# A change to a kernel

A Trainium2 kernel in raw Bass. Each change is traced through the code before it is run; then its result is given, and at the end why.

## The inputs

The reference program's inputs, by name, type and shape:

~~~text
L0_attn_x: float32 [4, 512, 512]
L0_attn_Wq: float32 [512, 512]
L0_attn_bq: float32 [512]
L0_attn_Wk: float32 [512, 512]
L0_attn_bk: float32 [512]
L0_attn_Wv: float32 [512, 512]
L0_attn_bv: float32 [512]
L0_attn_Wo: float32 [512, 512]
L0_attn_bo: float32 [512]
L0_ffn_SU_ug: float32 [512]
L0_ffn_SU_dp: float32 [2048]
L0_ffn_Wscale_ug: float32 [4096]
L0_ffn_Wscale_dp: float32 [512]
L0_ffn_W_up: float32 [2048, 512]
L0_ffn_W_gate: float32 [2048, 512]
L0_ffn_W_down: float32 [512, 2048]
L0_c: float32 [4, 512]
L0_wmod: float32 [512, 3072]
~~~

## The kernel

This version passes the check below. Parts that the changes do not touch are left out, as marked.

~~~python
from contextlib import ExitStack
import numpy as np
import concourse.bass as bass
from concourse import mybir
F32 = mybir.dt.float32
F32R = mybir.dt.float32r
ALU = mybir.AluOpType
ACT = mybir.ActivationFunctionType
AX = mybir.AxisListType
P = 128
B = 4
T = 512
H = 512
NT = T // P
KB = H // P
# ... lines 16 to 18 left out
G = NH // HG
# ... lines 20 to 23 left out
EB = IB // NE
# ... lines 25 to 35 left out
def rope_tables():
    inv = (np.float32(1.0) / np.float32(ROPE_BASE) ** (np.arange(0, HS, 2, dtype=np.float32) / np.float32(HS)))
    ang = np.arange(T, dtype=np.float32)[None, :] * inv.astype(np.float32)[:, None]
    cos, sin = np.cos(ang), np.sin(ang)
    c = np.repeat(cos, 2, axis=0)
    s = np.stack([-sin, sin], axis=1).reshape(HS, T)
# ... lines 42 to 47 left out
def build_program(nc, a, stop=4):
    ctx = ExitStack()
    def sem(name):
        return ctx.enter_context(nc.semaphore(name))
    def dram(name, shape):
        return nc.dram_tensor(name, shape, F32, kind="Internal").ap()
    with ctx:
        out_gate_d = dram("out_gate_d", (B, H))
        attn_d = dram("attn_d", (B, G, P, T))
# ... lines 57 to 59 left out
        def keep(name, shape, dt=F32):
            return ctx.enter_context(nc.sbuf_tensor(name, shape, dt))
        ident = keep("ident", [P, P])
        had = keep("had", [P, P], F32R)
# ... lines 64 to 66 left out
        neg_half = keep("neg_half", [P, NT])
        bank = [ctx.enter_context(nc.psum_tensor(f"bank{i}", [P, 512], F32)) for i in range(8)]
        pair_w = [keep(f"pair_w_{part}", [P, KB, H], F32R) for part in ("hi", "lo")]
        pair_x = [keep(f"pair_x_{part}", [P, KB, T], F32R) for part in ("hi", "lo")]
# ... lines 71 to 76 left out
        pair_o = [nc.alloc_sbuf_tensor_at(f"pair_o_{part}", [P, KB, T], F32R, offset=arena_at + i * KB * T * 4)
                  for i, part in enumerate(("hi", "lo"))]
        gab = keep("gab", [P, 4, H])
        stage_attention(nc, a, sem, bank, dict(
            ident=ident, had=had, cols=cols, modc=modc, ffn_scale=ffn_scale, neg_half=neg_half,
            mod_acc=mod_acc, attn_d=attn_d, wd_d=wd_d, out_gate_d=out_gate_d, tile_a=tile_a, tile_b=tile_b,
            pair_w=pair_w, pair_x=pair_x, arena=arena, pair_o=pair_o, gab=gab, ga_d=ga_d, x1_d=x1_d))
        if stop >= 3:
            h2_hi = keep("h2_hi", [P, KB, B * T], F32R)
            h2_lo = keep("h2_lo", [P, KB, B * T], F32R)
# ... lines 87 to 89 left out
            tensors = dict(
                ident=ident, had=had, cols=cols, modc=modc, neg_half=neg_half, attn_d=attn_d, mod_acc=mod_acc,
                out_gate_d=out_gate_d, x1_d=x1_d, wd_d=wd_d, ffn_scale=ffn_scale, h2_hi=h2_hi, h2_lo=h2_lo,
# ... lines 93 to 95 left out
            stage_tail(nc, a, sem, bank, tensors)
# ... lines 97 to 101 left out
def stage_attention(nc, a, sem, bank, t):
    ctx = ExitStack()
    with ctx:
        def sb(name, shape, dt=F32):
            return ctx.enter_context(nc.sbuf_tensor(name, shape, dt))
        w_hi, w_lo = ([t["pair_w"][part]] + [sb(f"w{n}_{name}", [P, KB, H], F32R) for n in "kv"]
                      for part, name in enumerate(("hi", "lo")))
        rope = [sb(f"rope_{n}", [P, T]) for n in ("cos", "sin")]
        xt = t["tile_a"]
        stats = sb("stats", [P, NT, 6])
        mean_var = sb("mean_var", [P, NT, 2])
        var_eps = sb("var_eps", [P, NT])
        rstd = sb("rstd", [P, NT])
        ht_f = sb("ht_f", [P, 2, T])
        ht = (t["pair_x"], t["pair_o"])
        qk_raw = sb("qk_raw", [P, 2, T])
        qk_swap = sb("qk_swap", [P, 2, T])
        qk_rot = sb("qk_rot", [P, 2, 2, T])
        bv_wide = sb("bv_wide", [P, H])
        v_sb = t["arena"][:, 2 * NT:4 * NT, :].rearrange("p (i t) n -> p i t n", i=2)
        probs = sb("probs", [P, HG, T])
        probs_t = [sb(f"probs_t{pair}", [P, HG, 2 * (pair + 1), 2 * P]) for pair in range(2)]
        neg_max = sb("neg_max", [P, 2, U])
        row_sum = sb("row_sum", [P, 2, U])
        row_inv = sb("row_inv", [P, U])
        inv_wide = sb("inv_wide", [P, NT, HG, HS])
        inv_t = sb("inv_t", [P, T])
        attn_out = sb("attn_out", [P, 2, T])
        rows = sb("rows", [P, P])
        had_raw = sb("had_raw", [P, P])
        silu_c = sb("silu_c", [P, KB, HS])
        mod_w = t["tile_b"]
        wdn = sb("wdn", [P, 2, INTER])
# ... lines 135 to 141 left out
        s_bank, turn_bank, pr, vo = bank[0:HG], bank[HG:HG + 2], bank[6], bank[7]
        names = ("w_loaded0 w_loaded1 w_loaded2 head_loaded0 head_loaded1 tables_loaded w_split_hi w_split_lo v_split head_hi head_lo x_loaded stats_done aggr_done "
# ... lines 144 to 151 left out
                 "wd_loaded wd_stored butterfly act_passed dve_passed pool_passed")
# ... lines 153 to 228 left out
        def _(sp):
# ... lines 230 to 235 left out
            for i, table in enumerate(("cos", "sin")):
                sp.dma_start(rope[i][:], a[table]).then_inc(s["tables_loaded"], 16)
# ... lines 238 to 240 left out
            sp.dma_start(had_raw[:], a["had"]).then_inc(s["had_loaded"], 16)
# ... lines 242 to 265 left out
            for m in range(M):
# ... lines 267 to 300 left out
                if m % 3 == 2 and m < 3 * KB:
                    k = m // 3
                    sp.wait_ge(s["butterfly"], (k + 1) * FLIES)
# ... lines 304 to 318 left out
        def _(pe):
            def project(kind, m, lo, hi):
                w, b = "qkvo".index(kind), m // G
                cs = slice(m % G * P, (m % G + 1) * P)
# ... lines 323 to 327 left out
                if lo == 0:
                    if (kind, m) == ("q", 1):
                        pe.wait_ge(s["qk_free"], qk_freed("q", 0))
                    elif kind == "q" and m and m + 1 < M:
                        pe.wait_ge(s["v_free"], m + 2)
                    elif kind == "q" and m:
                        pe.wait_ge(s["qk_free"], qk_freed("k", m - 1))
                    elif (kind, m) == ("k", M - 1):
                        pe.wait_ge(s["o_free"], 1)
                    elif kind == "o" and m < 2:
                        pe.wait_ge(s["qk_free"], qk_freed("qk"[m], M - 1))
                    elif kind == "o" and m < 6:
                        pe.wait_ge(s["o_free"], m)
                    elif kind == "o":
                        pe.wait_ge(s["exp_done"], M * U)
                    elif kind == "k" and m:
                        pe.wait_ge(s["qk_free"], qk_freed("q", m))
                    elif (kind, m) == ("v", 1):
                        pe.wait_ge(s["qk_free"], qk_freed("k", 1))
                    elif (kind, m) == ("v", 3):
                        pe.wait_ge(s["v_free"], 2)
                    elif (kind, m) == ("v", 2):
                        pe.wait_ge(s["v_free"], 1)
                    elif kind == "v" and m:
# ... lines 352 to 354 left out
                    elif kind in "qk" and m == 0:
                        pe.wait_ge(s["head_lo"], w + 1)
                    elif kind in "qk" and m == 1:
                        pe.wait_ge(s["w_split_lo"], w + 1)
                    elif (kind, m) == ("v", 0):
                        pe.wait_ge(s["v_split"], 1)
                for i in range(lo, hi):
# ... lines 362 to 368 left out
                    lhs, rhs = (h[:, kb, cs], wt[:, kb, :]) if kind in "vo" else (wt[:, kb, cs], h[:, kb, :])
# ... lines 370 to 492 left out
        def _(act):
# ... lines 494 to 507 left out
            nc.scalar.activation(silu_c[:, :, 0:B], s_bank[0][:, R_C:R_N].rearrange("p (b k) -> p k b", b=B),
                                 ACT.Silu).then_inc(s["silu_done"], 1)
            nc.scalar.activation(inv_t[:, 0:NT], t["neg_half"][:], ACT.Exp)
# ... lines 511 to 550 left out
            def evac_turn(m, q):
                if (m, q) in NORM_AT:
                    evac_norm(*NORM_AT[m, q])
                elif (m, q) in MOD_AT:
# ... lines 555 to 612 left out
        def _(dve):
# ... lines 614 to 626 left out
            def norm_aggregate(b):
# ... lines 628 to 631 left out
                nc.vector.tensor_scalar(var_eps[:], mean_var[:, :, 1], EPS, None, ALU.add).then_inc(s["vareps_done"], 1)
# ... lines 633 to 657 left out
            def add_v_bias(n):
# ... lines 659 to 661 left out
                nc.vector.tensor_tensor(v_sb[:, n // NT % 2, n % NT, :], (vo if n in (0, 2) else pr)[:], bv_wide[:],
                                        ALU.add).then_inc(s["v_free"], 1)
# ... lines 664 to 673 left out
            def normalize_output(m):
# ... lines 675 to 678 left out
                elif m >= 2:
                    dve.wait_ge(s[f"attn_stored{m % 2}"], m // 2 * 16)
                nc.vector.tensor_tensor(attn_out[:, m % 2, :], vo[:], inv_t[:], ALU.mult).then_inc(s["vo_free"], 1)
            def add_mod(b):
                dve.wait_ge(s["turn_free"], turned("mod", b) + 2)
                dve.wait_ge(s["mod_added"], b + 1)
                nc.vector.tensor_tensor(t["mod_acc"][:], ht_f[:, 1, :], t["mod_acc"][:], ALU.add).then_inc(s["mod_added"], 1)
            def gates(part):
# ... lines 687 to 694 left out
                else:
                    dve.wait_ge(s["gate_chain"], 3)
                    nc.vector.scalar_tensor_tensor(out=sign, in0=sign, scalar=-1.0, in1=size,
                                                   op0=ALU.add, op1=ALU.mult).then_inc(s["gate_chain"], 1)
# ... lines 699 to 727 left out
            def add_output(i):
# ... lines 729 to 731 left out
                nc.vector.tensor_tensor(x, x, ht_f[:, i % 2, :], ALU.add).then_inc(s["o_added"], 1)
            nc.vector.memset(t["neg_half"][:], -0.5).then_inc(s["c_zero"], 1)
# ... lines 734 to 749 left out
            nc.vector.tensor_scalar(t["modc"][:, 1, :, :], scale, 1.0, None, ALU.add).then_inc(s["modc_done"], 1)
# ... lines 751 to 760 left out
            for which in range(2):
# ... lines 762 to 765 left out
                nc.vector.tensor_tensor(qk_rot[:, 0, which, :], qk_rot[:, 0, which, :], qk_swap[:, which, :],
                                        ALU.add).then_inc(s["rotated"], 1)
            split_lo(1)
            def constants():
                dve.wait_ge(s["had_loaded"], 16)
                nc.vector.tensor_copy(t["had"][:], had_raw[:])
# ... lines 772 to 889 left out
        def _(pool):
# ... lines 891 to 894 left out
            def power(b):
                pool.wait_ge(s["vareps_done"], b + 1)
                nc.gpsimd.tensor_tensor(rstd[:], var_eps[:], t["neg_half"][:], ALU.pow).then_inc(s["rstd_done"], 1)
# ... lines 898 to 903 left out
            def rope_add(m, which):
                pool.wait_ge(s["sin_done"], 2 * m + which + 1)
                pool.wait_ge(s["cos_done"], 2 * m + which + 1)
                nc.gpsimd.tensor_tensor(qk_rot[:, m % 2, which, :], qk_rot[:, m % 2, which, :], qk_swap[:, which, :],
                                        ALU.add).then_inc(s["rotated"], 1)
# ... lines 909 to 918 left out
            def add_bias(i):
# ... lines 920 to 923 left out
                nc.gpsimd.tensor_tensor(x, x, gab[:, 2 * (i // NT) + 1, :], ALU.add).then_inc(s["x_ready"], 1)
# ... lines 925 to 931 left out
            def fly(b, i):
# ... lines 933 to 935 left out
                else:
                    pool.wait_ge(s["butterfly"], b * FLIES + level * FLY_PIECES)
# ... lines 938 to 942 left out
                nc.gpsimd.tensor_tensor(w[:, ms, op, ns], v[:, ms, 0, ns], v[:, ms, 1, ns],
                                        (ALU.add, ALU.subtract)[op]).then_inc(s["butterfly"], 1)
# ... lines 945 to 975 left out
                    for kb in POOL_WO.get((m, q), ()):
                        split_wo_lo(kb)
                    for of, kb in POOL_OT.get((m, q), ()):
                        split_ot_lo(of, kb)
                    for i in POOL_X.get((m, q), ()):
                        add_bias(i)
            for h in range(HG):
                mask(M * U - HG + h)
            split_ot_lo(3, 2)
            for kb in range(KB):
                split_ot_lo(2, kb)
def weight_step(nc, t, wd_t, j, out):
    if j < 2 * EB:
        which, ib = divmod(j, EB)
        for kb in range(KB):
            ins = nc.tensor.transpose(out[:, kb * P:(kb + 1) * P], t["raw_ug"][:, which, ib, kb * P:(kb + 1) * P],
                                      t["ident"][:])
    elif j % 2 == 0:
        ib = j // 2 - EB
        for ht in range(KB):
            ins = nc.tensor.transpose(out[:, ht * P:(ht + 1) * P], t["raw_dn"][:, ht, ib * P:(ib + 1) * P], t["ident"][:])
    else:
        for i, part in enumerate(wd_t):
            ins = nc.tensor.matmul(out[:], t["had"][:], part, start=i == 0, stop=i == 1)
    return ins
def weight_parts(wd_t, slot, j):
    if j < 2 * EB:
        which, ib = divmod(j, EB)
        return [w[:, which, :, ib * P:(ib + 1) * P] for w in slot[0:2]]
    if j % 2 == 0:
        return wd_t
    return [w[:, j // 2 - EB, :] for w in slot[2:4]]
def weight_source(j, out):
    return out[:].rearrange("p (k n) -> p k n", k=KB) if j < 2 * EB else out[:]
def slice_rows(a, t):
    return (a["L0_ffn_W_up"].rearrange("(e i p) h -> e p i h", i=EB, p=P),
            a["L0_ffn_W_gate"].rearrange("(e i p) h -> e p i h", i=EB, p=P),
            t["wd_d"].rearrange("k p (e n) -> e p k n", n=EB * P))
def stage_tail(nc, a, sem, bank, t):
    ctx = ExitStack()
    with ctx:
        def sb(name, shape, dt=F32):
            return ctx.enter_context(nc.sbuf_tensor(name, shape, dt))
        wo_hi, wo_lo = t["pair_x"]
        ot_parts = {2: t["pair_o"], 3: t["pair_w"]}
        wd_t = [t["wd_t_hi"][:], nc.alloc_sbuf_tensor_at("wd_t_lo", [P, H], F32R, offset=t["mod_acc_at"])[:]]
        gab = t["gab"]
        act_f = sb("act_f", [P, 2, T])
        gated = act_f
        z_at = nc.sbuf_base
# ... lines 1026 to 1031 stand in the diff
        rstd = sb("rstd2", [P, B, NT])
        shift = sb("shift2", [P, B, NT])
        z = (z_even, t["arena"][:, 0:NT, :]) * 2
        z2 = (t["tile_b"][:], t["arena"][:, NT:2 * NT, :], t["tile_a"][:], t["arena"][:, NT:2 * NT, :])
        ACC_AT = (2, 3, 1, 0)
        def acc(b, tt):
            return t["arena"][:, ACC_AT[b] * NT + tt, :]
        def acc_of(b):
            return t["arena"][:, ACC_AT[b] * NT:(ACC_AT[b] + 1) * NT, :]
        slots = [t["slot0"], [w[:].rearrange("p a n -> p (a n)").rearrange("p (w k n) -> p w k n", w=2, k=KB)
                              for w in t["pair_w"]] + wdn1]
        act_hi, act_lo = (x[:].rearrange("p (a i) t -> p a i t", a=2) for x in t["pair_x"])
        out_gate, last_y = (gab[:, 2 * i:2 * i + 2, :] for i in range(2))
# ... lines 1045 to 1053 stand in the diff
            if n < 0:
                return bank[4 + i % 2], i - 2
            return bank[4 + n % 3], i - 3 if n > 2 else (i - 2, i - 2, -1)[n]
        names = ("x3_loaded gab_loaded x_ready o_psum o_free o_added "
                 "stats_done aggr_done vareps_done rstd_done shift_done normed tr_psum tr_free "
                 "x1_stored1 x1_stored2 x1_stored3 fly1 fly2 h_psum hi_done h_free "
                 "modc_psum modc_chain ug0_loaded dn0_loaded prep0_psum prep0_hi prep0_lo "
                 "ug_loaded dn_loaded turned prep_psum prep_hi prep_lo g_psum u_psum silu_done "
                 "act_done act_hi_done act_split y_psum acc_done og_loaded0 og_loaded1 x1_loaded0 x1_loaded1 "
                 "acc_gated acc_based out_done out_stored act_passed")
        s = {n: sem("c_" + n) for n in names.split()}
        block = ctx.enter_context(nc.Block())
        SB, CB = (slice(n * HS, n * HS + B) for n in (1, 2))
        BE = B * EB
        LAST = NE - 1
        fs = t["ffn_scale"]
        x_by_batch = a["L0_attn_x"].rearrange("b (t p) h -> b p t h", p=P)
        x1_by_batch = t["x1_d"].rearrange("b t p h -> b p t h")
        out_by_batch = a["out"].rearrange("b (t p) h -> b p t h", p=P)
        up_blocks, gate_blocks = (a[n].rearrange("(e j i) (k a c) -> e a i k j c", e=NE, i=SQ, k=KB, a=QD)
                                  for n in ("L0_ffn_W_up", "L0_ffn_W_gate"))
        down_blocks = t["wd_d"].rearrange("k (f i) (e g a c) -> e a g i k f c", i=SQ, e=NE, g=EB, a=QD)
        raw_ug = t["raw_ug"][:].rearrange("p w i n -> p w (i n)").rearrange("p w (k j c) -> p w k j c", k=KB, c=SQ)
        raw_dn = t["raw_dn"][:].rearrange("p k n -> p (k n)").rearrange("p (g k f c) -> p g k f c", g=EB, k=KB, c=SQ)
        JB = P // SQ
        def o_tile(i):
            return (i // NT - 2) * NT + i % NT
        def turn_source(j):
            if j < 2 * EB:
                which, ib = divmod(j, EB)
                return raw_ug[:, which, :, ib * JB:(ib + 1) * JB, :]
            return raw_dn[:, j // 2 - EB, :, :, :]
        def turn_number(e, j):
            return (e - 1) * 3 * EB + (j if j < 2 * EB else EB + j // 2)
        def is_turned(j):
            return j < 2 * EB or j % 2 == 0
        def step_source(e, j):
            if not is_turned(j):
                return prep_bank[:]
            out = turned[:, turn_number(e, j) % 2, :]
            return out.rearrange("p (k n) -> p k n", k=KB) if j < 2 * EB else out
        def steps_at(e, j):
            if e == LAST:
                return ()
            return ((), (), (0,), (1,), (2,), (3, 4), (5, 6), (7,))[j] if e == 0 else (j,)
        def order():
            for e in range(NE):
                for j in range(BE):
                    downs = []
                    if e == 0:
                        downs = {4: [0], 5: [1], 6: [2]}.get(j, [])
                    elif j % EB == 0:
# ... lines 1106 to 1131 left out
                if i == 14:
                    sp.wait_ge(s["prep0_psum"], 2 * EB)
                    load(1)
                sp.wait_ge(s["o_added"], o_tile(i) + 1)
                sp.dma_start(t["x1_d"][b, tt], x_home(t, b)[:, tt, :]).then_inc(s[f"x1_stored{b}"], 16)
            for b in range(2):
                sp.dma_start(out_gate[:, b, :], t["out_gate_d"][b].partition_broadcast(P)).then_inc(s[f"og_loaded{b}"], 16)
            for b in (2, 3):
                sp.wait_ge(s[f"x1_stored{b}"], 16 * NT)
            sp.wait_ge(s["prep0_psum"], WEIGHT_STEPS - 1)
            load_down(1)
            sp.wait_ge(s["h_psum"], 3 * KB)
            sp.dma_start(x1[0][:], x1_by_batch[0]).then_inc(s["x1_loaded0"], 16)
            for e in range(2, NE):
                sp.wait_ge(s["turned"], turn_number(e - 1, 2 * EB - 1) + 1)
                load(e)
                sp.wait_ge(s["turned"], turn_number(e, 0))
                load_down(e)
            sp.wait_ge(s["prep_lo"], LAST * WEIGHT_STEPS)
            sp.dma_start(x1[1][:], x1_by_batch[1]).then_inc(s["x1_loaded1"], 16)
            for b in range(1, B):
                sp.wait_ge(s["acc_based"], b * NT)
                if b + 1 < B:
                    sp.dma_start(x1[(b + 1) % 2][:], x1_by_batch[b + 1]).then_inc(s[f"x1_loaded{(b + 1) % 2}"], 16)
                sp.wait_ge(s["out_done"], b * NT)
                sp.dma_start(out_by_batch[b - 1], acc_of(b - 1)).then_inc(s["out_stored"], 16)
                if b + 1 < B:
                    sp.dma_start(out_gate[:, (b + 1) % 2, :], t["out_gate_d"][b + 1].partition_broadcast(P)).then_inc(
                        s[f"og_loaded{(b + 1) % 2}"], 16)
            for tt in range(NT):
                sp.wait_ge(s["out_done"], (B - 1) * NT + tt + 1)
                sp.dma_start(out_by_batch[B - 1][:, tt, :], acc(B - 1, tt)).then_inc(s["out_stored"], 16)
            sp.wait_ge(s["out_stored"], 16 * (B - 1 + NT))
        @block.tensor
        def _(pe):
            def output(i):
                b, tt = divmod(i, NT)
                hi, lo = ot_parts[b]
                ts = slice(tt * P, (tt + 1) * P)
                n = o_tile(i)
                if n >= 2:
                    pe.wait_ge(s["o_free"], n - 1)
                for kb in range(KB):
                    for part, (ot_, wo_) in enumerate(((hi, wo_hi), (lo, wo_hi), (hi, wo_lo))):
                        ins = nc.tensor.matmul(o_bank[n % 2][:], ot_[:, kb, ts], wo_[:, kb, :],
                                               start=kb == 0 and part == 0, stop=kb == KB - 1 and part == 2)
                ins.then_inc(s["o_psum"], 1)
            def transposes(b):
                for kb in range(KB):
# ... lines 1181 to 1187 stand in the diff
                            pe.wait_ge(s["normed"], b * NT + tt + 1)
                        ins = nc.tensor.transpose(t_bank[n % 2][:, tt * P:(tt + 1) * P],
# ... lines 1190 to 1210 stand in the diff
                        pe.wait_ge(s["prep0_lo"], j if j % 2 else j - 1)
                    if j >= 2 * EB:
                        pe.wait_ge(s["silu_done"], j - 2 * EB + 1)
                    weight_step(nc, t, wd_t, j, prep0_bank[j]).then_inc(s["prep0_psum"], 1)
            def up_gate(e, j):
                b, ib = divmod(j, EB)
                i = e * BE + j
                hi, lo = slots[e % 2][0:2]
                if e == 0 and ib == 0:
                    pe.wait_ge(s["h_free"], (b + 1) * KB)
                if e == 0 and j < EB:
                    pe.wait_ge(s["o_free"], 2 * NT - 1 + j)
                if (e, j) == (0, 0):
                    pe.wait_ge(s["prep0_lo"], 2 * EB)
                if e == 0 and EB <= j < 3 * EB:
                    pe.wait_ge(s["prep0_lo"], EB + j + 1)
                pe.wait_ge(s["act_done"], i + 1)
                for which, bk, done in ((1, g_bank, "g_psum"), (0, u_bank, "u_psum")):
                    for kb in range(KB):
                        for n, (w, h) in enumerate(((hi, t["h2_hi"]), (hi, t["h2_lo"]), (lo, t["h2_hi"]))):
                            ins = nc.tensor.matmul(bk[ib % 2][:], w[:, which, kb, ib * P:(ib + 1) * P],
                                                   h[:, kb, b * T:(b + 1) * T], start=kb == 0 and n == 0,
                                                   stop=kb == KB - 1 and n == 2)
                    ins.then_inc(s[done], 1)
            def down(n_):
                e, b = divmod(n_, B)
                half = b % 2
                hi, lo = slots[e % 2][2:4]
                pe.wait_ge(s["act_split"], n_ * EB + EB + 2)
                if e:
                    pe.wait_ge(s["prep_lo"], e * WEIGHT_STEPS)
                elif b == 0:
                    pe.wait_ge(s["h_free"], B * KB)
                for tt in range(NT):
                    ts = slice(tt * P, (tt + 1) * P)
                    out, last = y_place(n_ * NT + tt)
                    if last >= 0:
                        pe.wait_ge(s["acc_done"], last + 1)
                    for ib in range(EB):
                        for n, (x, w) in enumerate(((act_hi, hi), (act_lo, hi), (act_hi, lo))):
                            ins = nc.tensor.matmul(out[:], x[:, half, ib, ts], w[:, ib, :],
                                                   start=ib == 0 and n == 0, stop=ib == EB - 1 and n == 2)
                    ins.then_inc(s["y_psum"], 1)
            def prep(e, j):
                if is_turned(j):
                    return
                pe.wait_ge(s["prep_lo"], (e - 1) * WEIGHT_STEPS + j)
                weight_step(nc, t, wd_t, j, prep_bank).then_inc(s["prep_psum"], 1)
            for out, rs in zip(modc_bank, (SB, CB)):
                for kb in range(KB):
                    ins = nc.tensor.transpose(out[:, kb * B:(kb + 1) * B], t["mod_acc"][rs, kb * P:(kb + 1) * P],
                                              t["ident"][rs, rs])
                ins.then_inc(s["modc_psum"], 1)
            for i in range(8, 11):
# ... lines 1265 to 1273 stand in the diff
            output(15)
            for e, j, downs in order():
                if e and j == 0:
                    pe.wait_ge(s["prep_lo"], (e - 1) * WEIGHT_STEPS + 2 * EB)
                up_gate(e, j)
                if e == 0 and j < 2 * EB:
                    weights((2 * EB + j,))
                if (e, j) == (0, 0):
                    hadamard_128(1)
# ... lines 1283 to 1292 stand in the diff
                for n_ in downs:
                    down(n_)
            down(NE * B - 1)
        @block.scalar
        def _(act):
            def weights(steps):
                for j in steps:
                    act.wait_ge(s["prep0_psum"], j + 1)
                    nc.scalar.activation(weight_parts(wd_t, t["slot0"], j)[0], weight_source(j, prep0_bank[j]),
                                         ACT.Copy).then_inc(s["prep0_hi"], 1)
            def normalize(b):
                act.wait_ge(s["shift_done"], b + 1)
                if b:
                    act.wait_ge(s[f"x1_stored{b}"], 16 if b == 1 else 16 * NT)
                for tt in range(NT):
                    x = x_home(t, b)[:, tt, :]
                    nc.scalar.activation(x, x, ACT.Identity, bias=shift[:, b, tt:tt + 1],
                                         scale=rstd[:, b, tt:tt + 1]).then_inc(s["normed"], 1)
            def evacuate(b):
                if b == 0:
                    act.wait_ge(s["modc_chain"], 4)
                if b >= 2:
                    act.wait_ge(s["h_psum"], (b - 1) * KB)
                for kb in range(KB):
                    n = b * KB + kb
                    act.wait_ge(s["tr_psum"], n + 1)
                    nc.scalar.activation(z[b][:, kb, :], t_bank[n % 2][:], ACT.Identity,
                                         bias=t["modc"][:, 2, kb, b:b + 1],
                                         scale=t["modc"][:, 3, kb, b:b + 1]).then_inc(s["tr_free"], 1)
# ... lines 1322 to 1335 stand in the diff
                if (e, j) == (0, 0):
                    act.wait_ge(s["o_added"], 2 * NT)
                wait_apart(act, s["act_passed"], (s["g_psum"], i + 1), (s["act_split"], i + 1))
                nc.scalar.activation(act_f[:, ib % 2, :], g_bank[ib % 2][:], ACT.Silu,
                                     scale=fs[:, 1, e * EB + ib:e * EB + ib + 1]).then_inc(s["silu_done"], 1)
                if (e, j) == (0, 0):
                    normalize(2)
                if e == 0 and j < 2 * EB:
                    weights((2 * EB + j,))
                if (e, j) == (0, 0):
                    transform_hi(1)
                if (e, j) == (0, 1):
# ... lines 1348 to 1357 stand in the diff
                        act.wait_ge(s["turned"], turn_number(e + 1, step) + 1)
                    else:
                        act.wait_ge(s["prep_psum"], e * EB + step // 2 - EB + 1)
                    nc.scalar.activation(weight_parts(wd_t, slots[(e + 1) % 2], step)[0], step_source(e + 1, step),
                                         ACT.Copy).then_inc(s["prep_hi"], 1)
        @block.vector
        def _(dve):
            def gate_output(i):
                n = o_tile(i)
                dve.wait_ge(s["o_psum"], n + 1)
                if i == 12:
                    dve.wait_ge(s["gab_loaded"], 16)
                if n >= 2:
                    dve.wait_ge(s["o_added"], n - 1)
                nc.vector.tensor_tensor(gated[:, n % 2, :], o_bank[n % 2][:], gab[:, 2 * (i // NT - 2), :],
                                        ALU.mult).then_inc(s["o_free"], 1)
            def add_output(i):
                n = o_tile(i)
                dve.wait_ge(s["o_free"], n + 1)
                dve.wait_ge(s["x_ready"], n + 1)
                x = x_home(t, i // NT)[:, i % NT, :]
                nc.vector.tensor_tensor(x, x, gated[:, n % 2, :], ALU.add).then_inc(s["o_added"], 1)
            def row_stats(b, tt):
                if b >= 2:
                    dve.wait_ge(s["o_added"], o_tile(b * NT + tt) + 1)
                nc.vector.bn_stats(stats[:, tt, :], x_home(t, b)[:, tt, :]).then_inc(s["stats_done"], 1)
            def aggregate(b):
                dve.wait_ge(s["stats_done"], (b + 1) * NT)
                for tt in range(NT):
                    nc.vector.bn_aggr(mean_var[:, b, tt, :], stats[:, tt, :]).then_inc(s["aggr_done"], 1)
                dve.wait_ge(s["aggr_done"], (b + 1) * NT)
                nc.vector.tensor_scalar(var_eps[:, b, :], mean_var[:, b, :, 1], EPS, None, ALU.add).then_inc(s["vareps_done"], 1)
            def shift_of(b):
                dve.wait_ge(s["rstd_done"], b + 1)
                nc.vector.scalar_tensor_tensor(out=shift[:, b, :], in0=mean_var[:, b, :, 0], scalar=-1.0, in1=rstd[:, b, :],
                                               op0=ALU.mult, op1=ALU.mult).then_inc(s["shift_done"], 1)
            def modulation():
                dve.wait_ge(s["modc_psum"], 2)
                modc = t["modc"]
                to_shift, to_scale = (bk[:, 0:KB * B].rearrange("p (k b) -> p k b", k=KB) for bk in modc_bank)
                nc.vector.tensor_copy(modc[:, 2, :, :], to_shift).then_inc(s["modc_chain"], 1)
                nc.vector.tensor_scalar(modc[:, 3, :, :], to_scale, 1.0, None, ALU.add).then_inc(s["modc_chain"], 1)
                dve.wait_ge(s["modc_chain"], 2)
# ... lines 1401 to 1414 stand in the diff
                    dve.wait_ge(s["prep0_hi"], j + 1)
                    hi, lo = weight_parts(wd_t, t["slot0"], j)
                    nc.vector.tensor_tensor(lo, weight_source(j, prep0_bank[j]), hi.bitcast(F32),
                                            ALU.subtract).then_inc(s["prep0_lo"], 1)
            def transform_lo(b):
# ... lines 1420 to 1426 stand in the diff
            def activations(e, j):
                b, ib = divmod(j, EB)
                i = e * BE + j
                n_ = e * B + b
                half = b % 2
                dve.wait_ge(s["silu_done"], i + 1)
                dve.wait_ge(s["u_psum"], i + 1)
                f = act_f[:, ib % 2, :]
                nc.vector.scalar_tensor_tensor(out=f, in0=u_bank[ib % 2][:], scalar=fs[:, 0, e * EB + ib:e * EB + ib + 1],
                                               in1=f, op0=ALU.mult, op1=ALU.mult).then_inc(s["act_done"], 1)
                dve.wait_ge(s["act_done"], i + 3)
                if ib == 0 and n_ >= 2:
                    dve.wait_ge(s["y_psum"], (n_ - 1) * NT)
                nc.vector.tensor_copy(act_hi[:, half, ib, :], f).then_inc(s["act_hi_done"], 1)
                dve.wait_ge(s["act_hi_done"], i + 1)
                nc.vector.tensor_tensor(act_lo[:, half, ib, :], f, act_hi[:, half, ib, :].bitcast(F32),
                                        ALU.subtract).then_inc(s["act_split"], 1)
            def accumulate(n_):
                b = n_ % B
                for tt in range(NT):
                    i = n_ * NT + tt
                    dve.wait_ge(s["y_psum"], i + 1)
                    y = y_place(i)[0]
                    if n_ < B:
                        nc.vector.tensor_copy(acc(b, tt), y[:]).then_inc(s["acc_done"], 1)
                    else:
                        dve.wait_ge(s["acc_done"], i - B * NT + 1)
                        nc.vector.tensor_tensor(acc(b, tt), y[:], acc(b, tt), ALU.add).then_inc(s["acc_done"], 1)
            def base(b, tt):
                at = b * NT + tt
                if tt == 0:
                    dve.wait_ge(s[f"og_loaded{b % 2}"], 16 * (b // 2 + 1))
                    dve.wait_ge(s[f"x1_loaded{b % 2}"], 16 * (b // 2 + 1))
                    dve.wait_ge(s["acc_done"], (LAST - 1) * B * NT + (b + 1) * NT)
                nc.vector.tensor_tensor(acc(b, tt), acc(b, tt), out_gate[:, b % 2, :], ALU.mult).then_inc(s["acc_gated"], 1)
                dve.wait_ge(s["acc_gated"], at + 1)
                nc.vector.tensor_tensor(acc(b, tt), acc(b, tt), x1[b % 2][:, tt, :], ALU.add).then_inc(s["acc_based"], 1)
            def finish(b):
                for tt in range(NT):
                    n = b * NT + tt
                    i = (LAST * B + b) * NT + tt
                    dve.wait_ge(s["y_psum"], i + 1)
                    if n >= 2:
                        dve.wait_ge(s["out_done"], n - 1)
                    nc.vector.tensor_tensor(last_y[:, tt % 2, :], y_place(i)[0][:], out_gate[:, b % 2, :],
                                            ALU.mult).then_inc(s["acc_done"], 1)
                    dve.wait_ge(s["acc_done"], i + 1)
                    dve.wait_ge(s["acc_based"], n + 1)
                    nc.vector.tensor_tensor(acc(b, tt), last_y[:, tt % 2, :], acc(b, tt), ALU.add).then_inc(s["out_done"], 1)
            def close(n_):
                if n_ < LAST * B:
                    accumulate(n_)
                else:
                    finish(n_ - LAST * B)
            def turn(e, j):
                if j == 0:
                    dve.wait_ge(s["ug_loaded"], 16 * 2 * QD * e)
                if j == 2 * EB:
                    dve.wait_ge(s["dn_loaded"], 16 * QD * EB * e)
                n = turn_number(e, j)
                if n >= 2:
                    dve.wait_ge(s["prep_lo"], prep_number(n - 2) + 1)
                nc.vector.transpose(turned[:, n % 2, :], turn_source(j)).then_inc(s["turned"], 1)
            def prep_number(n):
                e, i = divmod(n, 3 * EB)
                return e * WEIGHT_STEPS + (i if i < 2 * EB else 2 * (i - EB))
            def evict_output(i):
                gate_output(i)
                add_output(i)
            def row_statistics(b):
                for tt in range(NT):
                    row_stats(b, tt)
                aggregate(b)
            modulation()
            row_statistics(0)
            evict_output(8)
            shift_of(0)
            evict_output(9)
# ... lines 1505 to 1520 stand in the diff
            for e, j, downs in order():
                for step in steps_at(e, j):
# ... lines 1523 to 1529 stand in the diff
                    weights((2 * EB + j,))
                if (e, j) == (0, 0):
                    transform_lo(1)
# ... lines 1533 to 1545 stand in the diff
                for step in steps_at(e, j):
                    dve.wait_ge(s["prep_hi"], e * WEIGHT_STEPS + step + 1)
                    hi, lo = weight_parts(wd_t, slots[(e + 1) % 2], step)
                    nc.vector.tensor_tensor(lo, step_source(e + 1, step), hi.bitcast(F32),
                                            ALU.subtract).then_inc(s["prep_lo"], 1)
                if (e, j) >= (LAST - 1, BE - 1) and (e, j) != (LAST, BE - 1):
                    b, ib = divmod((j + 1) % BE, EB)
                    for tt in range(ib * NT // EB, (ib + 1) * NT // EB):
                        base(b, tt)
            close(NE * B - 1)
        @block.gpsimd
        def _(pool):
            def add_bias(i):
                if i == 12:
                    pool.wait_ge(s["x3_loaded"], 16)
                    pool.wait_ge(s["gab_loaded"], 16)
                x = x_home(t, i // NT)[:, i % NT, :]
                nc.gpsimd.tensor_tensor(x, x, gab[:, 2 * (i // NT - 2) + 1, :], ALU.add).then_inc(s["x_ready"], 1)
# ... lines 1564 to 1594 stand in the diff
    "cos": rope_tables()[0],
    "sin": rope_tables()[1],
}
def kernel(**inputs):
    import concourse.bacc as _bacc
    from concourse.bass_utils import run_bass_kernel_spmd as _run
    nc = _bacc.Bacc("TRN2", target_bir_lowering=False, num_devices=1)
    arrays, aps = {}, {}
    for name, value in [*inputs.items(), *_CONSTANTS.items()]:
        value = np.ascontiguousarray(value)
        arrays[f"in_{name}"] = value
        aps[name] = nc.dram_tensor(f"in_{name}", value.shape, mybir.dt.from_np(value.dtype), kind="ExternalInput").ap()
    aps["out"] = nc.dram_tensor("out_0", (B, T, H), F32, kind="ExternalOutput").ap()
    build_program(nc, aps)
    return _run(nc, [arrays], core_ids=[0]).results[0]["out_0"]
~~~

## The check

Each version is built for the chip and then run in the instruction-level simulator with its race detector on. The run must end, and the outputs must be finite and agree with the reference within bounds. A version can fail by a data race, a semaphore race, a deadlock, NaN or inf, wrong values, a read of memory that it has not written, or a refusal by the build. The simulator fills memory that was never written with NaN and refuses most reads of bytes that still belong to an earlier tile. The race detector takes semaphore waits and drains, with what follows from them, as order. Queue order serves between TensorE's matmuls and transposes, except in the row-tile case below; on another engine it does not order a compute instruction's write after an earlier compute instruction's read, whatever the distance. It also counts as data races, when nothing orders them, two engines on one PSUM bank and 32-partition quadrant, reads included; two matmuls from different row tiles of one tiling mode into one bank and quadrant; and two Pool instructions in which different Q7 cores both read or both write the same 16 partitions, the cores being counted from each operand's start partition. A wait on an engine's compute instruction covers its earlier compute instructions. Most reads of SBUF or PSUM bytes last written under another tensor's name are refused, padding included.

## Change 1, to the kernel above

~~~diff
--- before.py
+++ after.py
@@ -1026,6 +1026,7 @@
         z_even = sb("z", [P, KB, T])[:]
         wdn1 = [nc.alloc_sbuf_tensor_at(f"wdn1_{part}", [P, EB, H], F32R, offset=z_at + i * EB * H * 4)
                 for i, part in enumerate(("hi", "lo"))]
+        table = sb("table", [P, NT])
         stats = sb("stats2", [P, NT, 6])
         mean_var = sb("mean_var2", [P, B, NT, 2])
         var_eps = sb("var_eps2", [P, B, NT])
@@ -1045,9 +1046,9 @@
         turned = t["tile_b"][:, 0:2, :]
         x1 = (t["tile_a"], t["tile_b"])
         o_bank, t_bank = bank[0:2], bank[6:8]
-        h_bank = (bank[2:6],) + (bank[4:8],) * (B - 1)
+        h_bank = bank[4:8]
         modc_bank = bank[2:4]
-        prep0_bank = bank[2:6] + bank[0:2] * 2
+        prep0_bank = bank[2:4] * 2 + bank[0:2] * 2
         g_bank, u_bank, prep_bank = bank[0:2], bank[2:4], bank[7]
         def y_place(i):
             n = i - B * NT
@@ -1181,7 +1182,7 @@
                     n = b * KB + kb
                     if n >= 2:
                         pe.wait_ge(s["tr_free"], n - 1)
-                    if b >= 2 and kb < 2:
+                    if b in (1, 2) and kb < 2:
                         pe.wait_ge(s["h_free"], (b - 1) * KB + 2 + kb + 1)
                     for tt in range(NT):
                         if kb == 0:
@@ -1190,21 +1191,21 @@
                                                   x_home(t, b)[:, tt, kb * P:(kb + 1) * P], t["ident"][:])
                     ins.then_inc(s["tr_psum"], 1)
             def hadamard_128(b):
-                pe.wait_ge(s["fly2"], 2 * b + 2)
-                if b == 0:
-                    pe.wait_ge(s["prep0_lo"], 2 * EB)
                 for kb in range(KB):
-                    if b == 1 and kb < 2:
-                        pe.wait_ge(s["h_free"], 2 + kb + 1)
-                    elif b > 1:
+                    pe.wait_ge(s["fly2"], 2 * b + kb // 2 + 1)
+                    if b:
                         pe.wait_ge(s["h_free"], (b - 1) * KB + kb + 1)
-                    nc.tensor.matmul(h_bank[b][kb][:], t["had"][:].bitcast(F32), z[b][:, kb, :], start=True,
+                    if b == 2 and kb >= 2:
+                        pe.wait_ge(s["tr_free"], 3 * KB + kb + 1)
+                    nc.tensor.matmul(h_bank[kb][:], t["had"][:].bitcast(F32), z[b][:, kb, :], start=True,
                                      stop=True).then_inc(s["h_psum"], 1)
             def weights(steps):
                 for j in steps:
                     if j == 0:
                         pe.wait_ge(s["modc_chain"], 2)
                         pe.wait_ge(s["ug0_loaded"], 32)
+                    if EB <= j < 2 * EB:
+                        pe.wait_ge(s["prep0_lo"], j - EB + 1)
                     if j == 2 * EB:
                         pe.wait_ge(s["dn0_loaded"], 16)
                     if j > 2 * EB:
@@ -1265,9 +1266,10 @@
                 output(i)
             transposes(0)
             output(11)
-            weights(range(2 * EB))
+            weights(range(EB))
             output(12)
             hadamard_128(0)
+            weights(range(EB, 2 * EB))
             output(13)
             transposes(1)
             output(14)
@@ -1283,10 +1285,9 @@
                 if (e, j) == (0, 1):
                     transposes(2)
                 if (e, j) == (0, 2):
+                    transposes(3)
                     hadamard_128(2)
                 if (e, j) == (0, 3):
-                    transposes(3)
-                if (e, j) == (0, 4):
                     hadamard_128(3)
                 for step in steps_at(e, j):
                     prep(e + 1, step)
@@ -1322,14 +1323,16 @@
             def transform_hi(b):
                 for kb in range(KB):
                     act.wait_ge(s["h_psum"], b * KB + kb + 1)
-                    nc.scalar.activation(t["h2_hi"][:, kb, b * T:(b + 1) * T], h_bank[b][kb][:],
+                    nc.scalar.activation(t["h2_hi"][:, kb, b * T:(b + 1) * T], h_bank[kb][:],
                                          ACT.Copy).then_inc(s["hi_done"], 1)
             normalize(0)
             evacuate(0)
-            weights(range(2 * EB))
+            weights(range(EB))
             normalize(1)
             transform_hi(0)
+            weights(range(EB, 2 * EB))
             evacuate(1)
+            nc.scalar.activation(table[:], t["neg_half"][:], ACT.Silu)
             for e, j, _ in order():
                 i = e * BE + j
                 ib = j % EB
@@ -1348,10 +1351,9 @@
                     evacuate(2)
                     normalize(3)
                 if (e, j) == (0, 2):
+                    evacuate(3)
                     transform_hi(2)
                 if (e, j) == (0, 3):
-                    evacuate(3)
-                if (e, j) == (0, 4):
                     transform_hi(3)
                 for step in steps_at(e, j):
                     if is_turned(step):
@@ -1401,14 +1403,15 @@
                 sign = t["cols"][:, R_SUU:R_SUU + KB].unsqueeze(2).to_broadcast([P, KB, B])
                 for n in (2, 3):
                     nc.vector.tensor_tensor(modc[:, n, :, :], modc[:, n, :, :], sign, ALU.mult).then_inc(s["modc_chain"], 1)
-            def differences_1(b):
+            def butterfly(b):
                 dve.wait_ge(s["tr_free"], (b + 1) * KB)
                 v = z[b].rearrange("p (m a) n -> p m a n", a=2)
                 w = z2[b].rearrange("p (m a) n -> p m a n", a=2)
+                nc.vector.tensor_tensor(w[:, :, 0, :], v[:, :, 0, :], v[:, :, 1, :], ALU.add).then_inc(s["fly1"], 1)
                 nc.vector.tensor_tensor(w[:, :, 1, :], v[:, :, 0, :], v[:, :, 1, :], ALU.subtract).then_inc(s["fly1"], 1)
-            def differences_2(b):
                 dve.wait_ge(s["fly1"], 2 * b + 2)
                 zb, wb = z[b], z2[b]
+                nc.vector.tensor_tensor(zb[:, 0:2, :], wb[:, 0:2, :], wb[:, 2:4, :], ALU.add).then_inc(s["fly2"], 1)
                 nc.vector.tensor_tensor(zb[:, 2:4, :], wb[:, 0:2, :], wb[:, 2:4, :], ALU.subtract).then_inc(s["fly2"], 1)
             def weights(steps):
                 for j in steps:
@@ -1420,7 +1423,7 @@
                 for kb in range(KB):
                     dve.wait_ge(s["hi_done"], b * KB + kb + 1)
                     cs = slice(b * T, (b + 1) * T)
-                    nc.vector.tensor_tensor(t["h2_lo"][:, kb, cs], h_bank[b][kb][:], t["h2_hi"][:, kb, cs].bitcast(F32),
+                    nc.vector.tensor_tensor(t["h2_lo"][:, kb, cs], h_bank[kb][:], t["h2_hi"][:, kb, cs].bitcast(F32),
                                             ALU.subtract).then_inc(s["h_free"], 1)
             dve.sem_inc(s["act_done"], 2)
             dve.sem_inc(s["act_split"], 2)
@@ -1505,16 +1508,15 @@
             row_statistics(1)
             evict_output(10)
             shift_of(1)
-            differences_1(0)
+            butterfly(0)
             evict_output(11)
-            differences_2(0)
-            weights(range(2 * EB))
+            weights(range(EB))
             evict_output(12)
             transform_lo(0)
+            weights(range(EB, 2 * EB))
             evict_output(13)
-            differences_1(1)
             evict_output(14)
-            differences_2(1)
+            butterfly(1)
             evict_output(15)
             row_statistics(2)
             shift_of(2)
@@ -1523,7 +1525,6 @@
                     if is_turned(step):
                         turn(e + 1, step)
                 if (e, j) == (0, 4):
-                    transform_lo(3)
                     close(0)
                 activations(e, j)
                 if e == 0 and j < 2 * EB:
@@ -1533,13 +1534,12 @@
                     row_statistics(3)
                 if (e, j) == (0, 1):
                     shift_of(3)
-                    differences_1(2)
-                    differences_2(2)
+                    butterfly(2)
                 if (e, j) == (0, 2):
                     transform_lo(2)
+                    butterfly(3)
                 if (e, j) == (0, 3):
-                    differences_1(3)
-                    differences_2(3)
+                    transform_lo(3)
                 for n_ in downs:
                     if n_:
                         close(n_)
@@ -1564,31 +1564,15 @@
             def power(b):
                 pool.wait_ge(s["vareps_done"], b + 1)
                 nc.gpsimd.tensor_tensor(rstd[:, b, :], var_eps[:, b, :], t["neg_half"][:], ALU.pow).then_inc(s["rstd_done"], 1)
-            def sums_1(b):
-                pool.wait_ge(s["tr_free"], (b + 1) * KB)
-                v = z[b].rearrange("p (m a) n -> p m a n", a=2)
-                w = z2[b].rearrange("p (m a) n -> p m a n", a=2)
-                nc.gpsimd.tensor_tensor(w[:, :, 0, :], v[:, :, 0, :], v[:, :, 1, :], ALU.add).then_inc(s["fly1"], 1)
-            def sums_2(b):
-                pool.wait_ge(s["fly1"], 2 * b + 2)
-                zb, wb = z[b], z2[b]
-                nc.gpsimd.tensor_tensor(zb[:, 0:2, :], wb[:, 0:2, :], wb[:, 2:4, :], ALU.add).then_inc(s["fly2"], 1)
             for i in range(8, 11):
                 add_bias(i)
             power(0)
             add_bias(11)
             power(1)
-            sums_1(0)
-            sums_2(0)
             for i in range(12, 16):
                 add_bias(i)
-            sums_1(1)
-            sums_2(1)
             power(2)
             power(3)
-            for b in (2, 3):
-                sums_1(b)
-                sums_2(b)
 _CONSTANTS = {
     "ident": np.eye(P, dtype=np.float32),
     "had": hadamard(P),
~~~

### Trace

1. Hunks in order.
   - `table` [P, NT] is allocated after `z` and `wdn1`.
   - `h_bank` becomes banks 4-7 for every batch. `prep0_bank` becomes 2,3,2,3,0,1,0,1.
   - `transposes`: the `h_free` wait now covers b = 1, 2.
   - `hadamard_128`: per-kb waits on `fly2`, `h_free` and, for b = 2, `tr_free`. PE `weights` gains a `prep0_lo` wait.
   - PE order: weights(0,1) before output(12), weights(2,3) after hadamard_128(0). `transposes(3)` moves to (0,2) and `hadamard_128(3)` to (0,3).
   - ACT: the same splits, a dummy Silu into `table`, `evacuate(3)` before `transform_hi(2)`.
   - DVE: `butterfly` does sums and differences. `transform_lo(3)` moves to (0,3).
   - Pool: `sums_1` and `sums_2` are removed.

2. Constants. `steps_at` lists eight j for e = 0, so BE = 8 and EB = 2. NT = KB = 4. `WEIGHT_STEPS` is 8, which agrees with steps 0..7.

3. `table`. `wdn1` takes 2 × 2 × 512 × 4 = 8192 bytes from `z_at`, and `z` is 4 × 512 × 4 = 8192, so `table` lies beyond both. It is 16 bytes per partition, so no space sum is needed. It is written once and never read. `neg_half` was set by the memset in the earlier stage and is only read here (Pool `power`, this Silu). The operands are fp32 SBUF [P, 4], legal on ScalarE.

4. Prep banks 2,3. Step 0 waits `modc_chain` 2, which follows both DVE reads of `modc_bank`. Does step 2 overwrite bank 2 while step 0 is read? PE waits `prep0_lo` j-EB+1: 1 for step 2, 2 for step 3. The DVE subtraction that posts it waited `prep0_hi`, so the ACT read is done too. `up_gate(0,0)` writes bank 2 after `prep0_lo` 4. Steps 4-7 keep banks 0,1,0,1 and their old waits. The index list still has 8 entries. Closed.

5. Banks 4-7 for batch 0. `hadamard_128(0)` writes banks 6,7, which `transposes(0)` used. `fly2` is posted by DVE after `dve.wait_ge(s["tr_free"], (b + 1) * KB)` = 4, so ACT's reads are over. `transposes(1)` then writes bank 6 (n = 4) after `h_free` 3 and bank 7 after `h_free` 4; those are the kb = 2 and kb = 3 reads. `h_free` follows `hi_done`, so both readers are finished.

6. Batch 1. `hadamard_128(1)` waits `h_free` kb+1 = 1..4 and `fly2` 3 or 4, after `tr_free` 8. `transposes(2)` waits `h_free` 7 and 8 for banks 6 and 7. The values match.

7. Batches 2 and 3. `transposes(3)` now precedes `hadamard_128(2)`. Tiles n = 12..15 go to banks 6,7,6,7. Could hadamard kb = 2 hit bank 6 before n = 14 is evacuated? It waits `tr_free` 3*4+2+1 = 15, and kb = 3 waits 16. kb = 0, 1 use banks 4,5 with `h_free` 5, 6. `transposes(3)` has no `h_free` wait, but the last Hadamard output in banks 6,7 was hadamard(1)'s, already released before `transposes(2)` on the same queue. `hadamard_128(3)` waits `h_free` 9..12, and its `fly2` 7 follows `tr_free` 16. No two engines meet on a bank.

8. First half of `fly2`. Waiting 2b+1 for kb 0,1 is enough only if the first increment is the sum. `butterfly` writes `zb[:, 0:2, :]` first, then `zb[:, 2:4, :]`. Both come from DVE, and kb 0,1 read only the first half. The counts stay 2 per batch for `fly1` and `fly2`. Only DVE's compute instructions increment them here, so no semaphore race is left.

9. Same-engine order in `butterfly`. Stage 2 reads `w` and overwrites `z`, which stage 1 read. The wait `fly1` 2b+2 covers both stage 1 instructions. Stage 2's two writes go to disjoint halves, and its inputs are in the other buffer. Operands are fp32, partition 0, SBUF.

10. Reuse of `z2` by DVE. `z2[3]` equals `z2[1]`. Is butterfly(1)'s read ordered before butterfly(3)'s write? DVE waited `hi_done` 8 in transform_lo(1), which follows `h_psum` 8 and so `fly2` 4. Likewise `turn(1, 0)` writes `tile_b`, read as `z2[0]`, after transform_lo(0) waited `hi_done` 4. acc(2) over `z2[3]` comes after `hi_done` 16. Closed by those chains.

11. Reuse of `z` by ACT. `evacuate(3)` writes `z[3]`, which is `z[1]`, after `h_psum` 8, i.e. hadamard(1). `evacuate(2)` waits 4. The new position of `evacuate(3)` before hadamard(2) does not change this need. `wdn1` lies over `z_even`; its first write is at step 5 in (0,6), after ACT waited `h_psum` 12 in transform_hi(2).

12. Deadlock, before the loop. PE: weights(0,1), output(12), hadamard(0), weights(2,3), output(13), transposes(1), output(14), output(15). DVE: butterfly(0), evict 11, weights(0,1), evict 12, transform_lo(0), weights(2,3), evict 13, evict 14, butterfly(1), evict 15. ACT: evacuate(0), weights(0,1), normalize(1), transform_hi(0), weights(2,3), evacuate(1). Output(13), n = 5, waits `o_free` 4, posted at evict 11. Output(14) waits 5 (evict 12), and output(15) waits 6 (evict 13). butterfly(1) waits `tr_free` 8 from transposes(1), issued earlier on PE. SP's `prep0_psum` 4 at i = 14 needs nothing of tile 14. normalize(1) waits `shift_done` 2, posted before butterfly(0).

13. Deadlock, (0,0) and (0,1). PE up_gate(0,0) needs `o_free` 7, `prep0_lo` 4 and `h_free` 4, all posted earlier. hadamard(1) needs `fly2` 4, posted before the loop. transposes(2) needs `h_free` 8 and `normed` 12, from the (0,0) parts of DVE and ACT. butterfly(2) needs `tr_free` 12, from ACT's evacuate(2), itself before normalize(3). normalize(3) needs shift_of(3), which precedes butterfly(2).

14. Deadlock, (0,2). PE: up_gate, weights(6), transposes(3), hadamard(2). ACT: silu, weights(6), evacuate(3), transform_hi(2). DVE: turn, activations, weights(6), transform_lo(2), butterfly(3). hadamard(2) kb 2 waits ACT's evacuate(3), which waits only transposes(3) and `h_psum` 8. transform_lo(2) follows transform_hi(2), and butterfly(3) needs `tr_free` 16, already reached. No cycle.

15. Deadlock, (0,3) and (0,4). hadamard(3) waits `fly2` 7, 8 and `h_free` 12, both from DVE's (0,2). transform_lo(3) waits ACT's transform_hi(3), also in (0,3). down(0) waits `h_free` 16 and `act_split` 4. Are slot 0's down weights ready at (0,4)? DVE runs weights(7) before transform_lo(3) in (0,3), so `h_free` 16 covers `prep0_lo` 8. Banks 4,5 for y are free by the same wait, and bank 7 for `prep` from (0,6) too. close(0) before activations(0,4) is safe: up_gate(0,4) needs only `act_done` 5.

16. Removed Pool blocks. Their waits on `tr_free` and `fly1` go with them, and `butterfly` holds both. Pool's add_bias(12..15) may start earlier, but keeps `x3_loaded` and `gab_loaded`. SP's waits before the x3 load and `x_home` are left out and untouched. `power(2)` and `power(3)` wait `vareps_done` 3 and 4, from row_statistics(2) and (3), with no cycle.

17. Values. Sums and differences have the same operands as before, and `h_bank[kb]` is used alike by PE, ACT and DVE. Nothing alters the arithmetic.

18. Weighing. No fault stands. The riskiest new access is hadamard_128(2) into banks 6,7 after transposes(3), closed by `pe.wait_ge(s["tr_free"], 3 * KB + kb + 1)`. The remaining doubt lies in the left-out SP lines. The forecast is that the version passes.

Verdict before the run: it passes the check (chance of passing: 90 in 100).

### Result

The version passed the check. It also gave the right result on a Trainium2 chip.

## Why change 1 passed

A near version deadlocked:

~~~text
DeadlockException: Deadlock detected!
simulate(): machine quiescent with 24 timeline(s) still parked — deadlock:
  core 0 I-10004: parked on SemWait { wait: SyncWait { sync_type: semaphore, id: 203, ant_name: Some("c_tr_psum"), wait_mode: sem_ge_imm, wait_value: Some(13), wait_reg: None }, receive_overhead_ns: 8 }
  core 0 I-10574: parked on SemWait { wait: SyncWait { sync_type: semaphore, id: 211, ant_name: Some("c_hi_done"), wait_mode: sem_ge_imm, wait_value: Some(9), wait_reg: None }, receive_overhead_ns: 7 }
[cut]
~~~

From that version to this one:

~~~diff
--- before.py
+++ after.py
@@ -1183,5 +1183,5 @@
                     if n >= 2:
                         pe.wait_ge(s["tr_free"], n - 1)
-                    if b and kb < 2:
+                    if b in (1, 2) and kb < 2:
                         pe.wait_ge(s["h_free"], (b - 1) * KB + 2 + kb + 1)
                     for tt in range(NT):
~~~

The easiest place to break is the new order at (0, 2): PE issues `transposes(3)` before `hadamard_128(2)`.

The near version tested `if b and kb < 2`. With b = 3 and kb = 0 it waits `h_free` (3 - 1) * 4 + 2 + 0 + 1 = 11. Batches 0 and 1 supply only 8. Counts 9 to 12 come from `transform_lo(2)`, whose matmuls stand behind `transposes(3)` on PE's own queue.

The message fits. `c_tr_psum` at 13 is likely ACT in `evacuate(3)`, waiting for tile n = 12. `c_hi_done` at 9 is likely DVE in `transform_lo(2)`, waiting for ACT's `transform_hi(2)`, which follows `evacuate(3)`.

`if b in (1, 2) and kb < 2` removes the wait for b = 3 and exposes nothing. `transposes(2)` waited `h_free` 7 and 8, so the batch 1 Hadamard results in banks 6 and 7 were already read. Within the transposes, `pe.wait_ge(s["tr_free"], n - 1)` guards each bank's reuse. In the other direction, `hadamard_128(2)` waits `tr_free` 15 and 16 at kb = 2 and 3 before it writes those banks. These rules come from the code: each wait's count must be supplied by work not queued behind it, and both bank readers must finish before the rewrite.

The trace in hindsight. Steps 7 and 14 decided it: the first shows banks 6 and 7 already released, the second walks the three queues at (0, 2).

Step 15 is false where it says "up_gate(0,4) needs only `act_done` 5". With b = 2 and ib = 0 it also waits `h_free` 12, and since 2 <= 4 < 6 it waits `prep0_lo` 7. DVE posts both in earlier rounds, so the conclusion stands.

Step 18 names the `tr_free` wait as the riskiest point; the near run shows the narrowed `h_free` condition to be just as decisive. The pass settles the doubt about the left-out SP lines for the simulator's check, and the chip gave the right result in its own run.

To carry over. When a change moves one batch's transposes ahead of the previous batch's matmuls on the same TensorE queue, recompute every wait in the moved block and check that its count does not come from readers of the matmuls now queued behind it. Then name the earlier wait that still frees the shared banks.
